# A change to a kernel

A Trainium2 kernel in raw Bass. Each change is traced through the code before it is run; then its result is given, and at the end why.

## The inputs

From the reference program:

~~~python
kernel_name = 'mk_gnn_resnorm_d4_gnn_r32_5cd20b'
~~~

The reference program's inputs, by name, type and shape:

~~~text
x: float32 [3125, 64]
src: int32 [103125]
dst: int32 [103125]
edge_attr_3: float32 [103125, 3]
edge_attr_32: float32 [103125, 32]
L0_gnn_W1: float32 [64, 64]
L0_gnn_a_src1: float32 [4, 16]
L0_gnn_a_dst1: float32 [4, 16]
L0_gnn_b1: float32 [64]
L0_gnn_W2: float32 [64, 64]
L0_gnn_a_src2: float32 [1, 64]
L0_gnn_a_dst2: float32 [1, 64]
L0_gnn_b2: float32 [64]
L1_gnn_q1_w: float32 [64, 64]
L1_gnn_q1_b: float32 [64]
L1_gnn_k1_w: float32 [64, 64]
L1_gnn_k1_b: float32 [64]
L1_gnn_v1_w: float32 [64, 64]
L1_gnn_v1_b: float32 [64]
L1_gnn_e1_w: float32 [32, 64]
L1_gnn_s1_w: float32 [64, 64]
L1_gnn_s1_b: float32 [64]
L1_gnn_q2_w: float32 [64, 64]
L1_gnn_q2_b: float32 [64]
L1_gnn_k2_w: float32 [64, 64]
L1_gnn_k2_b: float32 [64]
L1_gnn_v2_w: float32 [64, 64]
L1_gnn_v2_b: float32 [64]
L1_gnn_e2_w: float32 [32, 64]
L1_gnn_s2_w: float32 [64, 64]
L1_gnn_s2_b: float32 [64]
L1_gnn_skip_w: float32 [128, 64]
L1_gnn_skip_b: float32 [64]
L2_gnn_Wd1: float32 [3, 64]
L2_gnn_bd1: float32 [64]
L2_gnn_g1: float32 [64]
L2_gnn_b1: float32 [64]
L2_gnn_Wd2: float32 [64, 64]
L2_gnn_bd2: float32 [64]
L2_gnn_g2: float32 [64]
L2_gnn_b2: float32 [64]
L2_gnn_W1: float32 [64, 64]
L2_gnn_W2: float32 [64, 64]
L2_gnn_W3: float32 [64, 64]
~~~

## The kernel

This version passes the check below. Parts that the changes do not touch are left out, as marked.

~~~python
import numpy as np
import concourse.bass as bass
from concourse import mybir
from contextlib import ExitStack
N, E, D = 3125, 103125, 64
NP, NT = 125, 25
T = 128
J = 4
W = J * T
G = 102
U = 3
B = 6
assert B % U == 0 and G % B == 0
S = G * W
EP = 2 * S
TILES = EP // T
# ... lines 17 to 20 left out
MLP_IN = ["gat1", "gat2"]
KINDS = ["gat1", "gat2", "tc1", "tc2", "pt", "gc1", "gc2"]
CI, CB, CM, CN = 0, 128, 256, 320
# ... lines 24 to 36 left out
def build(nc, a):
    f32, bf16, i32 = mybir.dt.float32, mybir.dt.bfloat16, mybir.dt.int32
    ALU, ACT, AX = mybir.AluOpType, mybir.ActivationFunctionType, mybir.AxisListType.X
    ds = bass.ds
    on_axis0 = lambda ap: bass.IndirectOffsetOnAxis(ap=ap, axis=0)
    ctx = ExitStack()
    def sb(name, shape, dt=f32):
        return ctx.enter_context(nc.sbuf_tensor(name, shape, dt))
    def dram(name, shape, dt=f32):
        return nc.dram_tensor(name, shape, dt, kind="Internal").ap()
    sems = {}
    def sem(name):
        if name not in sems:
            sems[name] = ctx.enter_context(nc.semaphore(name))
        return sems[name]
    def need(eng, name, value):
        if not isinstance(value, int) or value > 0:
            eng.wait_ge(sem(name), value)
    with ctx:
# ... lines 56 to 58 left out
        flags = dram("flags", [G, 2, 2 * W], bf16)
        ends = dram("ends", [EP, 128])
        ends3 = dram("ends3", [EP, 64])
        dist = dram("dist", [G, 128, W])
        starts_d = dram("starts_d", [N + 1])
        cst = sb("cst", [128, CW])
        ident, bones = cst[:, CI:CI + 128], cst[:, CB:CB + 128]
# ... lines 66 to 68 left out
        X = sb("X", [NP, NT, D])
        H = sb("H", [NP, NT, D])
        scratch = [sb(f"scratch{i}", [128, NT, D]) for i in range(3)]
        tmp, SK = [t[0:NP] for t in scratch[0:2]], scratch[2][0:NP]
# ... lines 73 to 76 left out
        h1T = sb("h1T", [65, NT, NP])
# ... lines 78 to 81 left out
        st1 = [sb(f"st{i}", [NP, NT]) for i in range(4)]
        idx_end = sb("idx_end", [NP, NT], i32)
        idx_a = sb("idx_a", [NP, NT], i32)
        idx_b = sb("idx_b", [NP, NT], i32)
        idx_t = sb("idx_t", [NP, NT], i32)
        midd = sb("midd", [64, 2], i32)
        cross = sb("cross", [64, 1])
        crossb = sb("crossb", [64, 1])
        wc = {"gat1": sb("wc_gat1", [65, 192]), "gat2": sb("wc_gat2", [65, 192]),
              "tc1": sb("wc_tc1", [65, 256]), "tc2": sb("wc_tc2", [65, 256]), "pt": sb("wc_pt", [65, 192])}
        wT = sb("wT", [64, 2, 64])
        avec = sb("avec", [64, 4])
        amat = sb("amat", [64, 2, 192])
        skw = sb("skw", [65, 2, 64])
        we = [sb(f"we{i}", [64, 128]) for i in range(2)]
# ... lines 97 to 103 stand in the diff
        ix = [sb(f"ix{i}", [128, 2 * J], i32) for i in range(U)]
        xd = [sb(f"xd{i}", [128, J, 2, 64]) for i in range(U)]
        fl = [sb(f"fl{i}", [128, 2 * W], bf16) for i in range(U)]
        ea = [sb(f"ea{i}", [128, W]) for i in range(U)]
        ex = [sb(f"ex{i}", [128, W]) for i in range(U)]
        sr = sb("sr", [128, W])
        sl = sb("sl", [128, W])
        M = [sb(f"M{i}", [128, W + 1]) for i in range(U)]
        arg = sb("arg", [128, 2 * W])
        ap = sb("ap", [128, 2 * W])
        pv = sb("pv", [128, W])
        num = [sb(f"num{i}", [128, W]) for i in range(U)]
        den = [sb(f"den{i}", [128, W]) for i in range(U)]
        O = [sb(f"O{i}", [128, 2, J, 128]) for i in range(U)]
        O3 = [o[:, :, :, 0:64] for o in O]
        mg = sb("mg", [128, 3])
        mgb = sb("mgb", [64, 3])
        mw = sb("mw", [64, 6])
        parity = sb("parity", [64, 2])
        ps = [ctx.enter_context(nc.psum_tensor(f"ps{i}", [128, 512], f32)) for i in range(8)]
        pX, pS, pV, pR, pN, pD = ps[0], ps[1], ps[2:5], ps[5], ps[6], ps[7]
        flat = lambda t: t.rearrange("p t c -> p (t c)")
        bc = lambda t: t.unsqueeze(2).to_broadcast([NP, NT, 64])
        class Chain:
            def __init__(self, name):
                self.eng, self.sem, self.n = None, sem(name), 0
            def __call__(self, instruction):
                self.n += 1
                instruction.then_inc(self.sem, 1)
                self.eng.wait_ge(self.sem, self.n)
        node_chain = Chain("vector_chain")
        def dve_chain(dve):
# ... lines 136 to 250 stand in the diff
            return KINDS.index(kind)
        def base(kind):
            return G * (int(kind[-1]) - 1) if kind.startswith("gc") else G * order(kind)
        def count(kind, it, c):
# ... lines 255 to 260 stand in the diff
            return 2 if kind.startswith("gc") else 4 if kind.startswith("gat") else 5
        def loads_before(kind):
# ... lines 263 to 273 stand in the diff
        def pass_sp(sp, kind):
            gc = kind.startswith("gc")
            if not gc:
                sp.wait_ge(sem(f"{kind}_spread"), 16 * 2 * NT)
            def step(it, c, first, last):
                s = c % U
                g = B * it + c
                n = count(kind, it, c)
                if kind in MLP_IN and c % 2 == 0:
                    mlp_load(sp, kind, it, c)
                need(sp, f"{kind}_gathered{s}", 2 * J * 16 * lap(it, c))
                sp.dma_start(ix[s][:, :], a["src_g"][ds(g, 1), :, :].rearrange("a p j -> p (a j)")) \
                    .then_inc(sem(f"indices{s}"), 16)
                loaded = sem(f"loaded{s}")
                if gc:
                    need(sp, "gc_summed", n - U)
                    for h in range(2):
                        sp.dma_start(fl[s][64 * h:64 * h + 64, 0:W],
                                     flags[ds(g, 1), h, 0:W].to_broadcast([64, W])).then_inc(loaded, 16)
                    return
                need(sp, "shifted", n - U)
                need(sp, "values_turned", n - U)
                for h in range(2):
                    sp.dma_start(fl[s][64 * h:64 * h + 64, :], flags[ds(g, 1), h, :].to_broadcast([64, 2 * W])) \
                        .then_inc(loaded, 16)
                sv = spread.rearrange("(c g j p) f -> c g p j f", c=2, g=G, j=J)
                for h in range(2):
                    sp.dma_start(xd[s][:, :, h, :], sv[h, ds(g, 1)].rearrange("a p j f -> p (a j) f")) \
                        .then_inc(loaded, 16)
                if kind in ("tc1", "tc2"):
                    sp.dma_start(ea[s][0:64, :], a["ea32"][ds(g, 1), :, :].rearrange("a p j -> p (a j)")) \
                        .then_inc(loaded, 16)
# ... lines 306 to 312 stand in the diff
            def step(it, c, first, last):
                s = c % U
                pool.wait_ge(sem(f"indices{s}"), 16 * (uses(kind, it, c) + 1))
                need(pool, "gc_turned" if gc else "values_turned", count(kind, it, c) - U)
                if not isinstance(it, int):
                    pool.nop(nofuse=True)
                for h in range(2):
                    for j in range(J):
                        k = h * J + j
                        src = table3 if gc else table
                        to = Gt[s][:, j, 0, 64 * h:64 * h + 64] if gc else Gt[s][:, j, h, :]
# ... lines 324 to 330 stand in the diff
            ek = 128 if kind == "pt" else 64
            VS = 2 if gat else U
            def turn(out, s, half, signal):
                if edge is not None:
                    pe.matmul(out[:, :], edge[0:ek, :], ea[s][0:ek, :], start=True, stop=False)
                for j in range(J):
                    rows = Gt[s][:, j, :, :].rearrange("p c f -> p (c f)")[:, half:256:2]
                    cols = out[:, T * j:T * j + T]
                    if edge is None:
                        last = pe.transpose(cols, rows, ident)
                    else:
                        last = pe.matmul(cols, rows, ident, start=False, stop=(j == J - 1))
                last.then_inc(sem(signal), 1)
            def turn_targets(it, c):
                s = c % U
                n = count(kind, it, c)
                pe.wait_ge(sem(f"loaded{s}"), loads_before(kind) + 16 * nload(kind) * (lap(it, c) + 1))
                need(pe, "spread_out", n - 1)
                for j in range(J):
                    last = pe.transpose(pX[:, T * j:T * j + T],
                                        xd[s][:, j, :, :].rearrange("p c f -> p (c f)"), ident)
                last.then_inc(sem("targets_turned"), 1)
            def turn_sources(it, c):
                s = c % U
                n = count(kind, it, c)
                pe.wait_ge(sem(f"{kind}_gathered{s}"), 2 * J * 16 * (lap(it, c) + 1))
                need(pe, "combined", n - 1)
                turn(pS, s, 0, "logits_turned")
                need(pe, "weighed", n - VS)
                turn(pV[c % VS], s, 1, "values_turned")
            def score(it, c):
# ... lines 362 to 364 left out
                need(pe, "arguments", n - 1)
                pe.matmul(pR[:, :], bones8[:, :], sr[:, :], start=True, stop=True).then_inc(sem("scored"), 1)
            def turn_back(it, c):
# ... lines 368 to 370 left out
                need(pe, "evacuated", n - 1)
                for j in range(J):
                    out, part = pD[:, T * j:T * j + T], den[s][:, T * j:T * j + T]
                    if gat:
                        pe.matmul(out, part, even, start=True, stop=False)
                        pe.matmul(out, M[s][:, T * j + 1:T * j + T + 1], odd, start=False, stop=True)
                    else:
                        pe.transpose(out, part, ident)
                pe.wait_ge(sem("numerated"), n)
                for j in range(J):
                    last = pe.transpose(pN[:, T * j:T * j + T], num[s][:, T * j:T * j + T], ident)
                last.then_inc(sem("turned_back"), 1)
            def step(it, c, first, last):
                s = c % U
                if not last:
# ... lines 386 to 402 stand in the diff
        def sum_pe(pe, kind):
            def turn_back(it, c):
                s = c % U
                n = count(kind, it, c)
                pe.wait_ge(sem("gc_summed"), n)
                need(pe, "gc_evacuated", n - 1)
                for j in range(J):
                    last = pe.transpose(pN[:, T * j:T * j + T], num[s][:, T * j:T * j + T], ident)
                last.then_inc(sem("gc_back"), 1)
            def step(it, c, first, last):
                s = c % U
                n = count(kind, it, c)
                pe.wait_ge(sem(f"{kind}_gathered{s}"), 2 * J * 16 * (lap(it, c) + 1))
                need(pe, "gc_summed", n - U)
                for j in range(J):
                    turned = pe.transpose(pV[s][:, T * j:T * j + T], Gt[s][:, j, 0, :], ident)
                turned.then_inc(sem("gc_turned"), 1)
                if not first:
                    turn_back(it, c - 1)
            walk(pe, step)
            turn_back(0, G - 1)
        def merge_states(dve, kind, gc):
            chain = dve_chain(dve)
            if gc:
                dve.wait_ge(sem("gc_summed"), base(kind) + G)
                chain(dve.tensor_copy(mg[:, 1:2], num[U - 1][:, W - 1:W]))
            else:
                dve.wait_ge(sem("numerated"), base(kind) + G)
                dve.wait_ge(sem("denominated"), base(kind) + G)
# ... lines 432 to 434 left out
            dve.sem_inc(sem("last"), 1)
            dve.wait_ge(sem("moved"), 16 * (order(kind) + 1))
# ... lines 437 to 439 left out
            else:
# ... lines 441 to 445 left out
                dve.wait_ge(sem("merge_exp"), order(kind) + 1)
# ... lines 447 to 452 left out
                if kind.startswith("gat"):
# ... lines 454 to 457 left out
        def sum_dve(dve, kind):
            def step(it, c, first, last):
# ... lines 460 to 463 left out
                need(dve, "gc_back", n - U)
                need(dve, "gc_summed", n - 1)
                dve.tensor_tensor_scan(num[s][:, :], fl[s][:, 0:W], pV[s][:, :], num[s - 1][:, W - 1:W],
                                       ALU.mult, ALU.add).then_inc(sem("gc_summed"), 1)
            walk(dve, step)
            merge_states(dve, kind, True)
        def pass_dve(dve, kind):
            tc, gat = kind in ("tc1", "tc2"), kind.startswith("gat")
            tc_base = base(kind) - base("tc1")
            logit = pR if tc else sl if gat else sr
# ... lines 474 to 480 left out
            def step(it, c, first, last):
# ... lines 482 to 488 left out
                if not last:
                    spread_targets(it, c + 1)
                if gat:
# ... lines 492 to 494 left out
                if not first:
                    weigh(it, c - 1)
                if gat:
                    need(dve, "turned_back", n - U)
                dve.tensor_copy(M[s][:, 0:1], M[s - 1][:, W:W + 1]).then_inc(sem("max_carried"), 1)
                if tc:
                    dve.wait_ge(sem("scored"), n - base("tc1"))
                elif gat:
                    dve.wait_ge(sem("logits"), n)
                else:
                    dve.wait_ge(sem("combined"), n)
                dve.tensor_tensor_scan(M[s][:, 1:W + 1], new, logit[:, :], M[s - 1][:, W:W + 1],
                                       ALU.add, ALU.max).then_inc(sem("maxima"), 1)
                if not first:
                    sum_denominators(it, c - 1)
                dve.wait_ge(sem("max_carried"), n)
                dve.wait_ge(sem("maxima"), n)
                need(dve, "exponentiated", n - 1)
# ... lines 513 to 525 stand in the diff
                dve.wait_ge(sem("exponentiated"), n)
                dve.wait_ge(sem("values_turned"), n)
                need(dve, "numerated", n - 1)
                values = pV[c % (2 if gat else U)]
                dve.tensor_tensor(pv[:, :], ap[:, W:2 * W], values[:, :], ALU.mult) \
                    .then_inc(sem("weighed"), 1)
            def sum_denominators(it, c):
                s = c % U
                n = count(kind, it, c)
                need(dve, "turned_back", n - U)
                need(dve, "denominated", n - 1)
                dve.tensor_tensor_scan(den[s][:, :], ap[:, 0:W], ap[:, W:2 * W], den[s - 1][:, W - 1:W],
                                       ALU.mult, ALU.add).then_inc(sem("denominated"), 1)
            def sum_numerators(it, c):
                s = c % U
                dve.wait_ge(sem("weighed"), count(kind, it, c))
# ... lines 542 to 548 stand in the diff
            if gat:
                mlp_tail_dve(dve, kind)
        def pass_act(act, kind):
            gc, gat = kind.startswith("gc"), kind.startswith("gat")
            w = 64 if gc else 128
            to = (ends3 if gc else ends).rearrange("(c g j p) f -> c g p j f", c=2, g=G, j=J)
            def exponentiate(it, c):
                s = c % U
                n = count(kind, it, c)
                act.wait_ge(sem("arguments"), n)
                act.wait_ge(sem("decays"), n)
                need(act, "denominated", n - 1)
                need(act, "numerated", n - 1)
                act.activation(ap[:, :], arg[:, :], ACT.Exp).then_inc(sem("exponentiated"), 1)
            def evacuate(it, c):
                s = c % U
                n = count(kind, it, c)
                act.wait_ge(sem("gc_back" if gc else "turned_back"), n)
                need(act, f"stored{s}", 32 * uses(kind, it, c))
                o = sem("gc_evacuated" if gc else "evacuated")
                for k, bank in enumerate([pN] if gc else [pN, pD]):
                    kept = act.activation(O[s][:, :, :, 64 * k:64 * k + 64],
                                          bank[:, :].rearrange("p (j c f) -> p c j f", j=J, c=2), ACT.Copy)
                kept.then_inc(o, 1)
                act.wait_ge(o, n)
                for h in range(2):
                    act.dma_start(to[h, ds(B * it + c, 1)].rearrange("a p j f -> p (a j) f"), O[s][:, h, :, 0:w]) \
                        .then_inc(sem(f"stored{s}"), 16)
            def step(it, c, first, last):
                s = c % U
                if gc:
# ... lines 580 to 592 stand in the diff
                act.activation(mw[:, 2:4], mw[:, 2:4], ACT.Exp).then_inc(sem("merge_exp"), 1)
            if gat:
                mlp_tail_act(act, kind)
        def merge_sp(sp, kind):
            gc = kind.startswith("gc")
            sp.wait_ge(sem("last"), order(kind) + 1)
            sp.dma_start(mgb[:, :], mg[64:128, :]).then_inc(sem("moved"), 16)
            sp.wait_ge(sem("merged"), order(kind) + 1)
            for s in range(U):
                sp.wait_ge(sem(f"stored{s}"), 32 * (G // U) * (order(kind) + 1))
            if gc:
                sp.dma_start(ends3[S - 1, :].rearrange("(f a) -> f a", a=1), mw[:, 4:5]) \
                    .then_inc(sem("row_merged"), 16)
            else:
# ... lines 607 to 617 left out
        def scatter_pool(pool, kind):
            pool.wait_ge(sem("tabled"), NT * (order(kind) + 1))
# ... lines 620 to 625 left out
        def tables_sp(sp, kind):
            sp.wait_ge(sem("tabled"), NT * (order(kind) + 1))
# ... lines 628 to 632 left out
        def turns_before(kind, tag):
            done = [(k, g) for k in SOFT for g in (("x", "h2") if k == "tc2" else ("x",))]
            return len(CH) * done.index((kind, tag))
        def turn_nodes_pe(pe, kind, x, tag):
            b = turns_before(kind, tag)
            for k, (t0, m) in enumerate(CH):
                if k >= 2:
                    pe.wait_ge(sem("nodes_kept"), b + k - 1)
                for i in range(m):
                    last = pe.transpose(ps[7 * (k % 2)][0:64, NP * i:NP * i + NP], x[:, t0 + i, :], ident[0:NP, 0:NP])
                last.then_inc(sem("nodes_turned"), 1)
# ... lines 644 to 650 left out
        def tables_pe(pe, kind, x, to):
# ... lines 652 to 655 left out
            for t in range(NT):
                if t >= 2:
                    pe.wait_ge(sem("tabled"), NT * order(kind) + t - 1)
                pe.matmul(ps[5 + t % 2][0:NP, 0:w.shape[1]], to[:, t, :], w[:, :], start=True, stop=True) \
                    .then_inc(sem("multiplied"), 1)
        def tables_dve(dve, kind):
            w = wc[kind].shape[1]
            for t in range(NT):
                dve.wait_ge(sem("multiplied"), NT * order(kind) + t + 1)
# ... lines 665 to 668 left out
        def layer_norm(c, dve, kind, x):
            c(dve.tensor_reduce(st1[0][:, :], x[:, :, :], AX, ALU.add))
            c(dve.tensor_scalar(st1[0][:, :], st1[0][:, :], -1.0 / D, None, ALU.mult))
# ... lines 672 to 674 left out
            c(dve.tensor_scalar(st1[0][:, :], st1[0][:, :], 1.0 / D, EPS, ALU.mult, ALU.add))
            dve.sem_inc(sem("variances"), 1)
            dve.wait_ge(sem("deviations"), NORMS.index(kind) + 1)
            c(dve.reciprocal(st1[1][:, :], st1[1][:, :]))
            c(dve.tensor_tensor(x[:, :, :], x[:, :, :], bc(st1[1][:, :]), ALU.mult))
        def sqrt_act(act, kind, tag):
            if tag == "std":
                act.wait_ge(sem("variances"), NORMS.index(kind) + 1)
# ... lines 683 to 686 left out
        def divide(c, dve, kind, out):
            dve.wait_ge(sem("taken"), 16 * NT * (order(kind) + 1))
# ... lines 689 to 691 left out
        def add_self_loops(c, dve, kind):
# ... lines 693 to 697 left out
            dve.wait_ge(sem("taken"), 16 * NT * (order(kind) + 1))
# ... lines 699 to 701 left out
            for k in range(2):
                c(dve.tensor_tensor(pairs(SK[:, :, :])[:, :, :, k], packed[:, :, :, 1],
                                    has[:, :].unsqueeze(2).to_broadcast([NP, NT, 32]), ALU.mult))
# ... lines 705 to 710 left out
            dve.wait_ge(sem("loop_exps"), 2 * (order(kind) + 1))
# ... lines 712 to 721 left out
        def post_dve(dve, kind):
            c = dve_chain(dve)
            nxt = KINDS[KINDS.index(kind) + 1] if kind != "gc2" else "out"
            if kind == "gat1":
                add_self_loops(c, dve, kind)
                c(dve.tensor_tensor(H[:, :, :], H[:, :, :],
                                    bias[:, 0:1, :].to_broadcast([NP, NT, 64]), ALU.add))
# ... lines 729 to 734 left out
            elif kind == "gat2":
                add_self_loops(c, dve, kind)
                c(dve.tensor_tensor(H[:, :, :], H[:, :, :],
                                    bias[:, 1:2, :].to_broadcast([NP, NT, 64]), ALU.add))
# ... lines 739 to 764 left out
            else:
                dve.wait_ge(sem("taken"), 16 * NT * (order(kind) + 1))
# ... lines 767 to 777 left out
        def post_act(act, kind):
            if kind.startswith("gat"):
                act.wait_ge(sem("loop_args"), order(kind) + 1)
                for t in (tmp[0], SK):
                    act.activation(t[:, :, :], t[:, :, :], ACT.Exp).then_inc(sem("loop_exps"), 1)
            if kind == "gat1":
                act.wait_ge(sem("elu_arg"), 1)
                act.activation(tmp[1][:, :, :], tmp[0][:, :, :], ACT.Exp).then_inc(sem("elu_exp"), 1)
# ... lines 786 to 791 left out
        def post_pe(pe, kind):
# ... lines 793 to 797 left out
            for t in range(NT):
# ... lines 799 to 801 left out
                pe.matmul(out, h1T[0:64, t, :], skw[0:64, 0, :], start=True, stop=False)
                pe.matmul(out, xT[:, t, :], skw[:, 1, :], start=False, stop=True).then_inc(sem("skipped"), 1)
        node_in = {"gat1": (X, xT), "gat2": (H, xT), "tc1": (X, xT), "tc2": (H, h1T), "pt": (X, xT)}
        DI = TT[:, :, :].rearrange("p t c -> p (t c)").bitcast(i32)
        cur, prv = DI[0:G, 0:2 * W], DI[0:G, 2 * W:4 * W]
# ... lines 807 to 811 left out
        fbuf = O[0][0:G, :, :, :].rearrange("p c j f -> p (c j f)").bitcast(bf16)
        def setup_sp(sp):
# ... lines 814 to 823 left out
            load(heads_i, a["heads"].unsqueeze(0).to_broadcast([NP, TILES]))
            load(midd[:, :], a["mid"].unsqueeze(0).to_broadcast([64, 2]))
# ... lines 826 to 829 left out
            row = lambda v: v.rearrange("(a f) -> a f", a=1)
            for k, v in enumerate(["L0_gnn_a_src1", "L0_gnn_a_dst1", "L0_gnn_a_src2", "L0_gnn_a_dst2"]):
                load(avec[:, k:k + 1], col(a[v].rearrange("h c -> (h c)")))
            for k in (1, 2):
                w = wc[f"tc{k}"]
                for i, q in enumerate("kvqs"):
                    load(w[0:64, 64 * i:64 * i + 64], a[f"L1_gnn_{q}{k}_w"][:, :])
                    load(w[64:65, 64 * i:64 * i + 64], row(a[f"L1_gnn_{q}{k}_b"]))
                for c in range(2):
                    load(we[k - 1][DE * c:DE * c + DE, 64 * c:64 * c + 64], a[f"L1_gnn_e{k}_w"][:, :])
                load(bias[:, k - 1, :], a[f"L0_gnn_b{k}"].unsqueeze(0).to_broadcast([NP, 64]))
            load(skw[0:64, 0, :], a["L1_gnn_skip_w"][0:64, :])
            load(skw[0:64, 1, :], a["L1_gnn_skip_w"][64:128, :])
            load(skw[64:65, 1, :], row(a["L1_gnn_skip_b"]))
            for i, q in enumerate(["W2", "W3", "W1"]):
                load(wc["pt"][0:64, 64 * i:64 * i + 64], a[f"L2_gnn_{q}"][:, :])
            for c in range(2):
                load(wd1[3 * c:3 * c + 3, 64 * c:64 * c + 64], a["L2_gnn_Wd1"][:, :])
                load(wd1[6:7, 64 * c:64 * c + 64], row(a["L2_gnn_bd1"]))
                load(wd2[64 * c:64 * c + 64, 64 * c:64 * c + 64], a["L2_gnn_Wd2"][:, :])
                for i, q in enumerate(["g1", "b1", None, "g2", "b2"]):
                    if q:
                        load(pv4[64 * c:64 * c + 64, i:i + 1], col(a[f"L2_gnn_{q}"]))
                load(bd2row[:, 64 * c:64 * c + 64], row(a["L2_gnn_bd2"]))
            assert n[0] == 16 * LOADS, n[0] // 16
# ... lines 855 to 862 left out
            sp.dma_start(starts_d[N:N + 1].unsqueeze(0), ecol[:, :]).then_inc(sem("starts_out"), 16)
# ... lines 864 to 869 left out
        ecol = sb("ecol", [1, 1])
        def setup_pool(pool):
            pool.wait_ge(sem("tile_index"), 1)
            for t in range(NT):
                pool.indirect_dma_start(out=rows_i[:, t, :], out_offset=None, in_=a["dst_rows"][:, :],
                                        in_offset=on_axis0(idx_t[:, t:t + 1])).then_inc(sem("rows_in"), 16)
        def setup_pe(pe):
            pe.wait_ge(sem("amat_made"), 1)
            for k in range(2):
                pe.matmul(ps[6][0:64, 192 * k:192 * k + 192], wT[:, k, :], amat[:, k, :], start=True, stop=True) \
                    .then_inc(sem("gat_weights"), 1)
            pe.matmul(ps[7][:, 0:1], bd2row[:, :], cst[0:1, CI:CI + 1], start=True, stop=True) \
                .then_inc(sem("bd2_turned"), 1)
        def setup_dve(dve):
# ... lines 884 to 891 stand in the diff
                dve.memset(w[64:65, :], 0.0)
            dve.memset(ecol[:, :], float(E))
            for s in (ex[U - 1], num[U - 1], den[U - 1], M[U - 1]):
                dve.memset(s[:, :], 0.0)
            dve.memset(mg[:, :], 0.0)
            dve.memset(epsc[:, :], EPS)
# ... lines 898 to 903 stand in the diff
                    block = amat[:, k, 128 * i:128 * i + 64]
                    mask = bones[0:64, 0:64] if k else hmask
                    c(dve.tensor_scalar(block, mask, avec[:, 2 * k + i:2 * k + i + 1], None, ALU.mult))
            c(dve.tensor_reduce(parity[:, 0:1], even[0:64, :], AX, ALU.add))
            c(dve.tensor_reduce(parity[:, 1:2], odd[0:64, :], AX, ALU.add))
            c(dve.tensor_scalar(bones8[:, :], bones, float(D) ** -0.5, None, ALU.mult))
            for t, p in ((wd1, 7), (wd2, 128), (bd2row, 1)):
                v = t[:, :].rearrange("p (c f) -> p c f", c=2)
                c(dve.tensor_reduce(mcol[0:p, :], v, AX, ALU.add))
                c(dve.tensor_scalar(mcol[0:p, :], mcol[0:p, :], -1.0 / D, None, ALU.mult))
                c(dve.tensor_tensor(v, v, mcol[0:p, :].unsqueeze(2).to_broadcast([p, 2, 64]), ALU.add))
            c(dve.tensor_scalar(wc["pt"][0:64, 0:64], wc["pt"][0:64, 0:64], -1.0, None, ALU.mult))
            dve.sem_inc(sem("amat_made"), 1)
            for k in range(2):
                dve.wait_ge(sem("gat_weights"), 2)
                c(dve.tensor_copy(wc[f"gat{k + 1}"][0:64, :], ps[6][0:64, 192 * k:192 * k + 192]))
            dve.wait_ge(sem("bd2_turned"), 1)
            c(dve.tensor_copy(pv4[:, 2:3], ps[7][:, 0:1]))
# ... lines 922 to 937 left out
            c(dve.tensor_tensor(R[:, :, :], R[:, :, :], nid.unsqueeze(2).to_broadcast([NP, NT, 128]), ALU.is_lt))
            c(dve.tensor_reduce(starts[:, :], R[:, :, :], AX, ALU.add))
            c(dve.scalar_tensor_tensor(starts[:, :], st1[0][:, :], float(T), starts[:, :], ALU.mult, ALU.add))
# ... lines 941 to 959 left out
            def place(out, value, keep):
# ... lines 961 to 967 left out
            place(idx_a, t1[:, :], t2[:, :])
            c(dve.tensor_scalar(t1[:, :], endsn[:, :], -1.0, float(3 * S), ALU.mult, ALU.add))
            c(dve.tensor_scalar(t2[:, :], endsn[:, :], float(S), None, ALU.is_gt))
            place(idx_b, t1[:, :], t2[:, :])
# ... lines 972 to 977 left out
        def _(sp):
            setup_sp(sp)
            for kind in KINDS:
# ... lines 981 to 986 left out
                if kind == "pt":
                    for q in range(U):
                        sp.wait_ge(sem(f"mlp_stored{q}"), 16 * (G // U))
# ... lines 990 to 995 left out
        def _(pool):
# ... lines 997 to 1005 left out
        def _(pe):
# ... lines 1007 to 1013 left out
        def _(dve):
# ... lines 1015 to 1021 left out
        def _(act):
# ... lines 1023 to 1028 left out
WEIGHTS = (["L0_gnn_" + w for w in ("a_src1", "a_dst1", "b1", "a_src2", "a_dst2", "b2")]
           + [f"L1_gnn_{w}{k}_{p}" for k in (1, 2) for w in "qkvs" for p in "wb"]
           + ["L1_gnn_e1_w", "L1_gnn_e2_w", "L1_gnn_skip_w", "L1_gnn_skip_b"]
           + ["L2_gnn_" + w for w in ("Wd1", "bd1", "g1", "b1", "Wd2", "bd2", "g2", "b2", "W1", "W2", "W3")])
def lay_out(inputs):
    f = {k: np.asarray(v) for k, v in inputs.items()}
    def streams(v, pad):
        v = np.concatenate([v, np.full((EP - E,) + v.shape[1:], pad, v.dtype)])
        return np.stack([v[:S], v[S:][::-1]])
    src = streams(f["src"], 0).reshape(2, G, J, T)
    dst = np.concatenate([f["dst"], np.full(EP - E, N, f["dst"].dtype)])
    both = streams(f["dst"], N)
    arrays = {
        "x": f["x"],
        "consts": shape_constants(),
        "src_g": np.ascontiguousarray(src.transpose(1, 3, 0, 2).reshape(G, T, 2 * J)),
        "dst_s": np.ascontiguousarray(np.concatenate([np.full((2, 1), -1, both.dtype), both], 1)),
        "dst_rows": dst.reshape(TILES, T),
        "heads": np.ascontiguousarray(dst[::T]),
        "mid": np.ascontiguousarray(dst[S - 1:S + 1]),
        "w1t": np.ascontiguousarray(f["L0_gnn_W1"].T),
        "w2t": np.ascontiguousarray(f["L0_gnn_W2"].T),
    }
    for name, key, k in (("ea32", "edge_attr_32", DE), ("ea3", "edge_attr_3", 3)):
        v = streams(f[key], 0).reshape(2, G, W, k)
        arrays[name] = np.ascontiguousarray(v.transpose(1, 0, 3, 2).reshape(G, 2 * k, W))
# ... lines 1055 to 1057 left out
def kernel(**inputs):
# ... lines 1059 to 1066 left out
    a["out"] = nc.dram_tensor("out_0", (N, D), mybir.dt.float32, kind="ExternalOutput").ap()
# ... lines 1068 to 1070 left out
~~~

## The check

Each version is built for the chip and then run in the instruction-level simulator with its race detector on. The run must end, and the outputs must be finite and agree with the reference within bounds. A version can fail by a data race, a semaphore race, a deadlock, NaN or inf, wrong values, a read of memory that it has not written, or a refusal by the build. The simulator fills memory that was never written with NaN and refuses most reads of bytes that still belong to an earlier tile. The race detector takes semaphore waits and drains, with what follows from them, as order. Queue order serves between TensorE's matmuls and transposes, except in the row-tile case below; on another engine it does not order a compute instruction's write after an earlier compute instruction's read, whatever the distance. It also counts as data races, when nothing orders them, two engines on one PSUM bank and 32-partition quadrant, reads included; two matmuls from different row tiles of one tiling mode into one bank and quadrant; and two Pool instructions in which different Q7 cores both read or both write the same 16 partitions, the cores being counted from each operand's start partition. A wait on an engine's compute instruction covers its earlier compute instructions. Most reads of SBUF or PSUM bytes last written under another tensor's name are refused, padding included.

## Change 1, to the kernel above

~~~diff
--- before.py
+++ after.py
@@ -97,7 +97,7 @@
         bias = sb("bias", [NP, 2, 64])
         wd1 = sb("wd1", [7, 128])
         wd2 = sb("wd2", [128, 128])
-        pv4 = sb("pv4", [128, 5])
+        pv4 = sb("pv4", [128, 6])
         mcol = sb("mcol", [128, 2])
         epsc = sb("epsc", [128, 1])
         Gt = [sb(f"Gt{i}", [128, J, 2, 128]) for i in range(U)]
@@ -136,115 +136,184 @@
             node_chain.eng = dve
             return node_chain
         MG = G // 2
-        LAG = 5
-        TAIL = [MG - 2, MG - 1]
-        assert G % 4 == 2 and MG % U == 0
-        mu, mvar = pR, pV[2]
-        ring = [scratch[i][:, :, :].rearrange("p t c -> p (t c)")[:, W * j:W * j + W]
-                for i in range(2) for j in range(3)]
-        msq, root = [scratch[2][:, :, :].rearrange("p t c -> p (t c)")[:, W * j:W * j + W] for j in range(2)]
-        mx = ea
-        def mlp_layer(it, c):
-            k, b = c % 2, (c - LAG * (c % 2)) // 2
-            loop = not isinstance(it, int)
-            return (k, it, b) if c >= 0 and (b >= 0 or loop) else None
-        def mlp_count(kind, it, b):
-            return MG * order(kind) + B // 2 * it + b + 1
+        LAG = 7
+        K = 2 * J
+        BATCHES = G // U + 1
+        LATE = [m for m in range(G, 2 * (MG - 1) + LAG + 1) if m % 2]
+        assert MG % U == 0 and len(LATE) == U and LAG >= 2 * U + 1
+        mu = mspread = pR
+        mv = pV[2][:, 0:2 * U * K]
+        rootT = pV[2][0:U * K, 128:256]
+        parts = lambda t: [t[:, :, :].rearrange("p t c -> p (t c)")[:, W * j:W * j + W] for j in range(3)]
+        ring = parts(scratch[0]) + parts(scratch[1])
+        first = parts(scratch[2])
+        second = [t[:, :] for t in ea]
+        early = h1T[0:64, :, :].rearrange("p t c -> p (t c)")
+        mx = [early[0:7, W * j:W * j + W] for j in range(U)]
+        picks = early[0:U * K, U * W:U * W + 64 * U * K]
+        msq = sb("msq", [128, W])
+        root = sb("root", [128, U * K])
+        roots = sb("roots", [U * K, 128])
+        def mlp_here(it, m):
+            return not isinstance(it, int) or m in LATE or (0 <= m < G and not (m % 2 and m < LAG))
+        def mlp_before(kind, it, m):
+            m = m // 2 if m < LAG else G - U + LATE.index(m) if m in LATE else m - U
+            return G * order(kind) + B * it + m
+        def mlp_done(kind, it, m):
+            return mlp_before(kind, it, m) + 1
+        def mlp_group(it, m):
+            return (m - LAG * (m % 2)) // 2
         def mlp_lap(kind, it, b):
             return MG // U * order(kind) + it + b // U
-        def mlp_slot(k, b):
-            return (2 * b + LAG * k) % (2 * U)
-        def all_before(eng, name, kind, k, it, b):
-            other = b - (LAG + 1) // 2 if k == 0 else b + LAG // 2
-            if other >= MG:
-                other = MG - 1
-            need(eng, f"{name}{k}", mlp_count(kind, it, b - 1))
-            need(eng, f"{name}{1 - k}", mlp_count(kind, it, other))
+        def batch_before(kind, it, i):
+            return BATCHES * order(kind) + B // U * it + i
+        def batch_layers(it, i):
+            return LATE if i == BATCHES - 1 else [m for m in range(U * i, U * i + U) if mlp_here(it, m)]
+        def batch_columns(m):
+            i, place = (BATCHES - 1, LATE.index(m)) if m in LATE else (m // U, m % U)
+            return i, K * (U * (i % 2) + place), K * place
         def mlp_load(sp, kind, it, c):
             b = c // 2
             q = b % U
-            need(sp, "mlp_product0", mlp_count(kind, it, b - U))
+            if b >= U or order(kind) > 0:
+                sp.wait_ge(sem("mlp_products"), mlp_done(kind, it, c - 2 * U))
             g = MG * order(kind) + B // 2 * it + b
-            sp.dma_start(mx[q][0:6, 0:W], a["ea3"][ds(g, 1), :, :].rearrange("a p j -> p (a j)")) \
+            sp.dma_start(mx[q][0:6, :], a["ea3"][ds(g, 1), :, :].rearrange("a p j -> p (a j)")) \
                 .then_inc(sem(f"mlp_in{q}"), 16)
-        def mlp_product(pe, kind, k, it, b):
-            q, n = b % U, mlp_count(kind, it, b)
-            if k == 0:
-                pe.wait_ge(sem(f"mlp_in{q}"), 16 * (mlp_lap(kind, it, b) + 1))
+        def mlp_product(pe, kind, it, m):
+            b = mlp_group(it, m)
+            if m % 2:
+                pe.wait_ge(sem("mlp_gelus"), mlp_done(kind, it, m - LAG))
+                w, x = wd2[:, :], first[b % U]
             else:
-                pe.wait_ge(sem("mlp_gelu0"), n)
-            all_before(pe, "mlp_scaled", kind, k, it, b)
-            w, x = (wd2[:, :], ring[mlp_slot(0, b)]) if k else (wd1[:, :], mx[q][0:7, 0:W])
-            pe.matmul(mu[:, :], w, x, start=True, stop=True).then_inc(sem(f"mlp_product{k}"), 1)
-        def mlp_variance(pe, kind, k, it, b):
-            pe.wait_ge(sem(f"mlp_squared{k}"), mlp_count(kind, it, b))
-            all_before(pe, "mlp_logged", kind, k, it, b)
-            pe.matmul(mvar[:, :], bones, msq, start=True, stop=True).then_inc(sem(f"mlp_variance{k}"), 1)
-        def mlp_root(act, kind, k, it, b):
-            n = mlp_count(kind, it, b)
-            act.wait_ge(sem(f"mlp_product{k}"), n)
-            all_before(act, "mlp_variance", kind, k, it, b)
-            if k:
-                act.activation(msq, mu[:, :], ACT.Square, bias=pv4[:, 2:3]).then_inc(sem("mlp_squared1"), 1)
-            else:
-                act.activation(msq, mu[:, :], ACT.Square).then_inc(sem("mlp_squared0"), 1)
-            act.wait_ge(sem(f"mlp_variance{k}"), n)
-            all_before(act, "mlp_scaled", kind, k, it, b)
-            act.activation(root, mvar[:, :], ACT.Ln, bias=epsc[:, :], scale=1.0 / D) \
-                .then_inc(sem(f"mlp_logged{k}"), 1)
-            act.wait_ge(sem(f"mlp_logged{k}"), n)
-            act.activation(root, root, ACT.Exp, scale=-0.5).then_inc(sem(f"mlp_rooted{k}"), 1)
-        def mlp_scale(dve, kind, k, it, b):
-            dve.wait_ge(sem(f"mlp_rooted{k}"), mlp_count(kind, it, b))
-            out = ring[mlp_slot(k, b)]
-            if k:
-                need(dve, f"mlp_stored{b % U}", 16 * mlp_lap(kind, it, b))
-                dve.scalar_tensor_tensor(out, mu[:, :], pv4[:, 2:3], root, ALU.add, ALU.mult) \
-                    .then_inc(sem("mlp_scaled1"), 1)
-            else:
-                need(dve, "mlp_product1", mlp_count(kind, it, b - U))
-                dve.tensor_tensor(out, mu[:, :], root, ALU.mult).then_inc(sem("mlp_scaled0"), 1)
-        def mlp_gelu(act, kind, k, it, b):
-            n = mlp_count(kind, it, b)
-            act.wait_ge(sem(f"mlp_scaled{k}"), n)
-            y = ring[mlp_slot(k, b)]
-            act.activation(y, y, ACT.Gelu, scale=pv4[:, 3 * k:3 * k + 1],
-                           bias=pv4[:, 1 + 3 * k:2 + 3 * k]).then_inc(sem(f"mlp_gelu{k}"), 1)
-        def mlp_store(act, kind, it, b):
-            act.wait_ge(sem("mlp_gelu1"), mlp_count(kind, it, b))
-            g = MG * order(kind) + B // 2 * it + b
-            act.dma_start(dist[ds(g, 1), :, :].rearrange("a p j -> p (a j)"), ring[mlp_slot(1, b)]) \
-                .then_inc(sem(f"mlp_stored{b % U}"), 16)
-        def mlp_gelus(act, kind, it, c):
-            layers = [mlp_layer(it, c - i) for i in range(U, 0, -1)]
-            for layer in layers:
-                if layer:
-                    mlp_gelu(act, kind, *layer)
-            for layer in layers:
-                if layer and layer[0]:
-                    mlp_store(act, kind, *layer[1:])
+                pe.wait_ge(sem(f"mlp_in{b % U}"), 16 * (mlp_lap(kind, it, b) + 1))
+                w, x = wd1[:, :], mx[b % U]
+            need(pe, "mlp_kept", mlp_before(kind, it, m))
+            pe.matmul(mu[:, :], w, x, start=True, stop=True).then_inc(sem("mlp_products"), 1)
+        def mlp_keep(act, kind, it, m):
+            act.wait_ge(sem("mlp_products"), mlp_done(kind, it, m))
+            u = ring[m % (2 * U)]
+            act.activation(u, mu[:, :], ACT.Identity, bias=pv4[:, 2 if m % 2 else 5:3 if m % 2 else 6]) \
+                .then_inc(sem("mlp_kept"), 1)
+            act.wait_ge(sem("mlp_kept"), mlp_done(kind, it, m))
+            need(act, "mlp_variances", mlp_before(kind, it, m))
+            act.activation(msq[:, :], u, ACT.Square).then_inc(sem("mlp_squared"), 1)
+        def mlp_variance(pe, kind, it, m):
+            i, column, _ = batch_columns(m)
+            pe.wait_ge(sem("mlp_squared"), mlp_done(kind, it, m))
+            need(pe, "mlp_logged", batch_before(kind, it, i - 1))
+            for j in range(J):
+                last = pe.matmul(mv[:, column + 2 * j:column + 2 * j + 2], msq[:, T * j:T * j + T],
+                                 bones[:, 0:128:64], start=True, stop=True)
+            last.then_inc(sem("mlp_variances"), 1)
+        def batch_roots(act, kind, it, i):
+            n = batch_before(kind, it, i)
+            act.wait_ge(sem("mlp_variances"), mlp_done(kind, it, batch_layers(it, i)[-1]))
+            need(act, "mlp_roots_turned", n)
+            act.activation(root[:, :], mv[:, K * U * (i % 2):K * U * (i % 2) + K * U], ACT.Ln,
+                           bias=epsc[:, :], scale=1.0 / D).then_inc(sem("mlp_logged"), 1)
+            act.wait_ge(sem("mlp_logged"), n + 1)
+            act.activation(root[:, :], root[:, :], ACT.Exp, scale=-0.5).then_inc(sem("mlp_rooted"), 1)
+        def batch_turn(pe, kind, it, i):
+            n = batch_before(kind, it, i)
+            pe.wait_ge(sem("mlp_rooted"), n + 1)
+            need(pe, "mlp_roots_kept", n)
+            pe.transpose(rootT, root[:, :], ident).then_inc(sem("mlp_roots_turned"), 1)
+        def batch_keep(dve, kind, it, i):
+            dve.wait_ge(sem("mlp_roots_turned"), batch_before(kind, it, i) + 1)
+            need(dve, "mlp_spread", mlp_before(kind, it, batch_layers(it, i)[0]))
+            dve.tensor_copy(roots[:, :], rootT).then_inc(sem("mlp_roots_kept"), 1)
+        def mlp_spread(pe, kind, it, m, product):
+            i, _, row = batch_columns(m)
+            pe.wait_ge(sem("mlp_roots_kept"), batch_before(kind, it, i) + 1)
+            pe.wait_ge(sem("mlp_kept"), mlp_done(kind, it, product))
+            need(pe, "mlp_scaled", mlp_before(kind, it, m))
+            for j in range(J):
+                r = row + 2 * j
+                last = pe.matmul(mspread[:, T * j:T * j + T], picks[:, 64 * r:64 * r + 128], roots[:, :],
+                                 start=True, stop=True)
+            last.then_inc(sem("mlp_spread"), 1)
+        def mlp_scale(dve, kind, it, m):
+            u = ring[m % (2 * U)]
+            dve.wait_ge(sem("mlp_spread"), mlp_done(kind, it, m))
+            dve.tensor_tensor(u, u, mspread[:, :], ALU.mult).then_inc(sem("mlp_scaled"), 1)
+        def mlp_gelus(act, kind, it, i):
+            layers = batch_layers(it, i)
+            for m in layers:
+                b, k = mlp_group(it, m), m % 2
+                act.wait_ge(sem("mlp_scaled"), mlp_done(kind, it, m))
+                if k and (b >= U or order(kind) > 0):
+                    act.wait_ge(sem(f"mlp_stored{b % U}"), 16 * mlp_lap(kind, it, b))
+                act.activation((second if k else first)[b % U], ring[m % (2 * U)], ACT.Gelu,
+                               scale=pv4[:, 3 * k:3 * k + 1], bias=pv4[:, 1 + 3 * k:2 + 3 * k]) \
+                    .then_inc(sem("mlp_gelus"), 1)
+            for m in layers:
+                if m % 2:
+                    b = mlp_group(it, m)
+                    act.wait_ge(sem("mlp_gelus"), mlp_done(kind, it, m))
+                    act.dma_start(dist[ds(MG * order(kind) + B // 2 * it + b, 1), :, :]
+                                  .rearrange("a p j -> p (a j)"), second[b % U]) \
+                        .then_inc(sem(f"mlp_stored{b % U}"), 16)
+        def mlp_due(it, m):
+            m = m - U - 1
+            return m if mlp_here(it, m) else None
+        def mlp_step_pe(pe, kind, it, c, place):
+            if place == 0 and c > 0 and mlp_here(it, c - 1):
+                mlp_variance(pe, kind, it, c - 1)
+            if place == 2 and c % U == 1 and c > U:
+                batch_turn(pe, kind, it, c // U - 1)
+            if place == (2 if c % U == 1 else 1) and mlp_due(it, c) is not None:
+                mlp_spread(pe, kind, it, mlp_due(it, c), last_layer(it, c - 1))
+            if place == 2 and mlp_here(it, c):
+                if mlp_due(it, c) is not None:
+                    pe.wait_ge(sem("mlp_scaled"), mlp_done(kind, it, mlp_due(it, c)))
+                mlp_product(pe, kind, it, c)
+        def last_layer(it, m):
+            while not mlp_here(it, m):
+                m -= 1
+            return m
+        def mlp_step_act(act, kind, it, c):
+            if c % U == 0 and c > U:
+                mlp_gelus(act, kind, it, c // U - 2)
+            if c % U == 0 and c > 0:
+                batch_roots(act, kind, it, c // U - 1)
+            if mlp_here(it, c):
+                mlp_keep(act, kind, it, c)
+        def mlp_step_dve(dve, kind, it, c, place):
+            if c % U == 1 and c > U and place == 1:
+                batch_keep(dve, kind, it, c // U - 1)
+            if place == (c % U == 1) and mlp_due(it, c) is not None:
+                mlp_scale(dve, kind, it, mlp_due(it, c))
         def mlp_tail_pe(pe, kind):
-            mlp_variance(pe, kind, *mlp_layer(0, G - 1))
-            for b in TAIL:
-                mlp_product(pe, kind, 1, 0, b)
-                mlp_variance(pe, kind, 1, 0, b)
+            full = G // U - 1
+            mlp_variance(pe, kind, 0, G - 1)
+            mlp_spread(pe, kind, 0, G - U - 1, G - 1)
+            batch_turn(pe, kind, 0, full)
+            for m in batch_layers(0, full):
+                mlp_spread(pe, kind, 0, m, G - 1)
+            pe.wait_ge(sem("mlp_scaled"), mlp_done(kind, 0, G - 1))
+            for m in LATE:
+                mlp_product(pe, kind, 0, m)
+                mlp_variance(pe, kind, 0, m)
+            batch_turn(pe, kind, 0, full + 1)
+            for m in LATE:
+                mlp_spread(pe, kind, 0, m, LATE[-1])
         def mlp_tail_act(act, kind):
-            left = [mlp_layer(0, c) for c in range(G - 1 - (G - 2) % U, G)]
-            for layer in left:
-                mlp_gelu(act, kind, *layer)
-            for layer in left:
-                if layer[0]:
-                    mlp_store(act, kind, *layer[1:])
-            for b in TAIL:
-                mlp_root(act, kind, 1, 0, b)
-            for b in TAIL:
-                mlp_gelu(act, kind, 1, 0, b)
-            for b in TAIL:
-                mlp_store(act, kind, 0, b)
+            full = G // U - 1
+            batch_roots(act, kind, 0, full)
+            mlp_gelus(act, kind, 0, full - 1)
+            mlp_gelus(act, kind, 0, full)
+            for m in LATE:
+                mlp_keep(act, kind, 0, m)
+            batch_roots(act, kind, 0, full + 1)
+            mlp_gelus(act, kind, 0, full + 1)
         def mlp_tail_dve(dve, kind):
-            mlp_scale(dve, kind, *mlp_layer(0, G - 1))
-            for b in TAIL:
-                mlp_scale(dve, kind, 1, 0, b)
+            full = G // U - 1
+            mlp_scale(dve, kind, 0, G - U - 1)
+            for i in (full, full + 1):
+                batch_keep(dve, kind, 0, i)
+                for m in batch_layers(0, i):
+                    mlp_scale(dve, kind, 0, m)
             for q in range(U):
                 dve.wait_ge(sem(f"mlp_stored{q}"), 16 * (MG // U) * (order(kind) + 1))
         def order(kind):
@@ -255,6 +324,8 @@
             return base(kind) + B * it + c + 1
         def lap(it, c):
             return B // U * it + c // U
+        def head(kind):
+            return 2 * B if kind in MLP_IN else B
         def rows_merged(kind):
             return sum(1 if k.startswith("gc") else 2 for k in KINDS[:order(kind) + 1])
         def nload(kind):
@@ -263,11 +334,11 @@
             return 16 * (G // U) * sum(nload(k) for k in KINDS[:order(kind)])
         def uses(kind, it, c):
             return (G // U) * order(kind) + lap(it, c)
-        def walk(eng, step):
-            for c in range(B):
+        def walk(eng, step, head=B):
+            for c in range(head):
                 step(0, c, c == 0, False)
-            with eng.Fori(0, G // B - 2) as it:
-                for c in range(B, 2 * B):
+            with eng.Fori(0, (G - B - head) // B) as it:
+                for c in range(head, head + B):
                     step(it, c, False, False)
             for c in range(G - B, G):
                 step(0, c, False, c == G - 1)
@@ -306,7 +377,7 @@
                 if kind == "pt":
                     sp.dma_start(ea[s][:, :], dist[ds(g, 1), :, :].rearrange("a p j -> p (a j)")) \
                         .then_inc(loaded, 16)
-            walk(sp, step)
+            walk(sp, step, head(kind))
         def pass_pool(pool, kind):
             gc = kind.startswith("gc")
             pool.wait_ge(sem("tables_written"), 16 * (order(kind) + 1))
@@ -324,7 +395,7 @@
                         pool.indirect_dma_start(out=to, out_offset=None, in_=src[:, :],
                                                 in_offset=on_axis0(ix[s][:, k:k + 1])) \
                             .then_inc(sem(f"{kind}_gathered{s}"), 16)
-            walk(pool, step)
+            walk(pool, step, head(kind))
         def pass_pe(pe, kind):
             gat = kind.startswith("gat")
             edge = None if gat else ident if kind == "pt" else we[int(kind == "tc2")]
@@ -386,17 +457,18 @@
                     turn_targets(it, c + 1)
                 if kind in ("tc1", "tc2"):
                     score(it, c)
-                if gat and mlp_layer(it, c - 1):
-                    mlp_variance(pe, kind, *mlp_layer(it, c - 1))
+                if gat:
+                    mlp_step_pe(pe, kind, it, c, 0)
+                    mlp_step_pe(pe, kind, it, c, 1)
                 if not last:
                     turn_sources(it, c + 1)
                 if not first:
                     turn_back(it, c - 1)
-                if gat and mlp_layer(it, c):
-                    mlp_product(pe, kind, *mlp_layer(it, c))
+                if gat:
+                    mlp_step_pe(pe, kind, it, c, 2)
             turn_targets(0, 0)
             turn_sources(0, 0)
-            walk(pe, step)
+            walk(pe, step, head(kind))
             turn_back(0, G - 1)
             if gat:
                 mlp_tail_pe(pe, kind)
@@ -513,13 +585,15 @@
                 dve.tensor_tensor(arg[:, W:2 * W], logit[:, :], M[s][:, 1:W + 1], ALU.subtract) \
                     .then_inc(sem("arguments"), 1)
                 dve.tensor_tensor(arg[:, 0:W], M[s][:, 0:W], new, ALU.add).then_inc(sem("shifted"), 1)
+                if gat:
+                    mlp_step_dve(dve, kind, it, c, 0)
                 if not first:
                     sum_numerators(it, c - 1)
                 dve.wait_ge(sem("shifted"), n)
                 dve.tensor_tensor(arg[:, 0:W], arg[:, 0:W], M[s][:, 1:W + 1], ALU.subtract) \
                     .then_inc(sem("decays"), 1)
-                if gat and mlp_layer(it, c - 1):
-                    mlp_scale(dve, kind, *mlp_layer(it, c - 1))
+                if gat:
+                    mlp_step_dve(dve, kind, it, c, 1)
             def weigh(it, c):
                 s = c % U
                 n = count(kind, it, c)
@@ -542,7 +616,7 @@
                 dve.tensor_tensor_scan(num[s][:, :], ap[:, 0:W], pv[:, :], num[s - 1][:, W - 1:W],
                                        ALU.mult, ALU.add).then_inc(sem("numerated"), 1)
             spread_targets(0, 0)
-            walk(dve, step)
+            walk(dve, step, head(kind))
             for part in (weigh, sum_denominators, sum_numerators):
                 part(0, G - 1)
             merge_states(dve, kind, False)
@@ -580,13 +654,11 @@
                     evacuate(it, c)
                     return
                 exponentiate(it, c)
-                if gat and c % U == 1:
-                    mlp_gelus(act, kind, it, c)
                 if not first:
                     evacuate(it, c - 1)
-                if gat and mlp_layer(it, c):
-                    mlp_root(act, kind, *mlp_layer(it, c))
-            walk(act, step)
+                if gat:
+                    mlp_step_act(act, kind, it, c)
+            walk(act, step, head(kind))
             if not gc:
                 evacuate(0, G - 1)
                 act.wait_ge(sem("merge_arg"), order(kind) + 1)
@@ -884,8 +956,10 @@
             c = dve_chain(dve)
             for t in (xT, h1T):
                 dve.memset(t[64:65, :, :], 1.0)
-            for t in mx:
-                dve.memset(t[0:32, 0:W], 1.0)
+            for x in mx:
+                dve.memset(x, 1.0)
+            dve.memset(pV[2][:, :], 0.0)
+            dve.memset(pv4[:, 5:6], 0.0)
             for t in (we[0], we[1], wd1, wd2):
                 dve.memset(t[:, :], 0.0)
             for w in (wc["gat1"], wc["gat2"], wc["pt"]):
@@ -898,6 +972,8 @@
             c(dve.memset(arg[:, :], 0.0))
             dve.sem_inc(sem("cleared"), 1)
             dve.wait_ge(sem("setup_loaded"), 16 * LOADS)
+            c(dve.tensor_copy(picks.rearrange("p (r f) -> p r f", f=64),
+                              ident[0:U * K, 0:U * K].unsqueeze(2).to_broadcast([U * K, U * K, 64])))
             for k in range(2):
                 c(dve.tensor_copy(amat[:, k, 64:128], ident[0:64, 0:64]))
                 for i in range(2):
~~~

### Trace

1. The hunks in order.
   - `pv4` grows to 6 columns.
   - The MLP helpers are replaced. `LAG` becomes 7, `K` 8, `BATCHES` 35 and `LATE` [103, 105, 107].
   - In PSUM, `mu` and `mspread` share `pR`. `mv` is `pV[2][:, 0:48]` and `rootT` is `pV[2][0:24, 128:256]`.
   - In SBUF, `ring` and `first` sit in scratch, `second` in `ea`, and `mx` and `picks` in `h1T`. `msq`, `root` and `roots` are new.
   - The semaphores become `mlp_in{q}`, `mlp_products`, `mlp_kept`, `mlp_squared`, `mlp_variances`, `mlp_logged`, `mlp_rooted`, `mlp_roots_turned`, `mlp_roots_kept`, `mlp_spread`, `mlp_scaled`, `mlp_gelus` and `mlp_stored{q}`.
   - `head` and `walk` peel 12 steps for gat kinds. The PE, DVE and ACT steps call the new hooks.
   - Setup fills `mx`, `pV[2]`, `pv4[:, 5:6]` and `picks`.

2. Does `walk` still cover every step? For gat kinds the head is c = 0..11. The loop has (102-6-12)/6 = 14 trips over c = 12..17, reaching 6*13+17 = 95. The tail is 96..101. Other kinds get 15 trips, as before. Coverage is complete.

3. Are the layer counts consistent? Head layers 0, 2, 4, 6 have before-values 0, 1, 2, 3. Layer 7 gives 7-3 = 4, 101 gives 98, and `LATE` gives 99, 100, 101, so each gat kind has 102 layers. In the loop m = 6 gives 6//2 = 3, equal to 6-3, so `6*it` adds correctly. Parities and slots (`m % 6`, `i % 2`) are unchanged by six steps. For gat2, `mlp_load` with c-6 = -6 waits for 102-3+1 = 100 products; gat1 ends at 102, so the wait is met.

4. Are the new operands legal and initialised? `picks` spans columns 1536..3071 of 3125 in `h1T`. The last slice begins at 64*22 and ends at 1536 within `picks`. The matmul has K = 24, M = 128 and N = 128. The variance matmul has two moving columns, `bones[:, 0:128:64]`. Unused `mv` columns are zeroed by `dve.memset(pV[2][:, :], 0.0)`, so `Ln` with the eps bias stays finite. `mx` row 6 keeps 1.0. No refusal or NaN appears here.

5. `pR`: can the product, keep, spread and scale meet? A spread waits `mlp_kept` of the latest product. A product waits `mlp_scaled` of the spread due in the same step, and also `mlp_kept` of earlier layers. At c = 7 nothing is due (m = 3), but product 6 already waited for the scale of layer 2. At c = 9 (due m = 5) product 8 had waited for layer 4. `pR` holds.

6. `pV[2]`: does ACT's `Ln` meet PE variance writes? `Ln` of batch i runs at c = 3i+3, before `mlp_keep` of that step on ACT. The next batch's variance waits `mlp_squared`, and a wait on that later ACT instruction covers the `Ln`. Against DVE's read of `rootT` for batch i-1 at c = 3i+1, ACT has waited `arguments` of step 3i+3, which DVE issues later. Both pairs are ordered.

7. `pV[2]` again: is DVE's `dve.tensor_copy(roots[:, :], rootT)` ordered before PE's next variance write? Ordinarily, at c % 3 == 1, PE runs `batch_turn` and then `mlp_spread`, whose `pe.wait_ge(sem("mlp_roots_kept"), ...)` closes it. At c = 4, due m = 0 supplies that spread.
   At c = 7, `mlp_due` gives m = 3, which `mlp_here(0, 3)` rejects: it is odd, below 7 and not in `LATE`. So PE issues `batch_turn(..., 1)` and then `mlp_product(..., 7)` with no wait on `mlp_roots_kept`.

8. Following that place. PE's step 8 begins with `turn_targets(9)`, waiting on `loaded0` and `spread_out` for step 8. DVE performs `spread_targets(it, c + 1)` for 8 early in its step 7, before its `batch_keep` at place 1. The `loaded0` chain comes from SP, whose wait `shifted` n-U reaches only step 6. Then place 0 runs `mlp_variance(..., 7)`.
   - It waits `mlp_squared` done(7) = 5. ACT's square follows `exponentiate(7)`, which waits `arguments` and `decays` of step 7.
   - DVE issues `decays` immediately before `mlp_step_dve(..., 1)`, so that wait does not cover the copy.
   - It also waits `mlp_logged` for batch_before(i-1) = 1, an ACT event.
   - `turn_sources`, with its `combined` wait, comes after place 0.

   So PE's write to `pV[2]` columns 16..23 on 128 partitions, quadrant 0 included (layer 7: i = 2, place 1, column 8*(0+1) = 8, which corrects those columns to 8..15), and DVE's read of `rootT` in quadrant 0 of that bank have no order. The PSUM page of the Trainium skill says different columns of one bank and quadrant still collide. This is a PSUM conflict at gat1 steps 7 and 8, and again in gat2.

9. `second` = `ea`: is the gelu write ordered after the earlier store's read? The only guard is `if k and (b >= U or order(kind) > 0)`. In the loop `mlp_gelus` runs at c = 12 (i = 2, m = 6, 7, 8) and c = 15 (i = 3, m = 9, 10, 11). The odd layers are 7, 9, 11, with local b = 0, 1, 2. The test sees local b rather than 3*it + b, so in gat1 (order 0) the wait is never emitted in any trip.
   At it = 1, group 3's gelu overwrites `ea[0]`, which the DMA of group 0 reads.

10. Does another wait close step 9? ACT also waits on `stored{s}` for later DMAs from its own queue. The DMA page of the Trainium skill says completion is not FIFO per issuing engine, although a full 16-engine increment follows earlier writes on those engines. The check takes semaphore waits as order, and no `mlp_stored` wait is met in the gat1 loop. The old code used `need` with a register value, which always waited. This is a second data race, somewhat dependent on how the check treats that DMA queue.

11. Deadlock: at c = 4, `batch_keep` on DVE waits `mlp_roots_turned`. PE reaches it at place 2 after `turn_sources` and `turn_back(3)`, whose inputs DVE has already issued. The spread at place 2 then waits `mlp_roots_kept`, and DVE scales next at place 1. No cycle shows. In the tail PE turns batch 33 after spreading layer 98, and DVE scales 98 first, so the order agrees.

12. Weighing: counts, shapes, `pR` and progress hold. Step 7's missing wait at c = 7 is met first, in the peeled head of gat1, and rests on printed lines. The dropped `mlp_stored` wait in the gat1 loop is a second, independent fault of the same class. The forecast is a data race.

Verdict before the run: it fails with a data race (chance of passing: 9 in 100).

### Result

The version failed with a data race.

~~~text
PsumBankConflict: PSUM bank conflict (core 0): PE WRITE(ps4) and the earlier DVE READ(ps4) both use PSUM bank 4, partitions 0-31, and nothing orders them: the earlier instruction is DVE instruction #275 and engine PE is only synchronized with DVE instructions through #274.
Prior Instruction I-13612 : DVE TensorCopy wait:S[mlp_spread]>=2 out=[dt.float32@roots_set:[[128, 24], [1, 128]]] in=[dt.float32@ps4_set+128:[[512, 24], [1, 128]]]  update:S[mlp_roots_kept]++1
Current Instruction I-8038 :  PE Matmult wait:S[mlp_logged]>=1 out=[dt.float32@ps4_set+8:[[512, 128], [1, 2]]] in=[dt.float32@cst_set+128:[[601, 128], [64, 2]], dt.float32@msq_set:[[512, 128], [1, 128]]] start_tensor_calc=True stop_tensor_calc=True tile_size=(128, 128) tile_position=(0, 0) 
~~~

## Trying a fix

Step 7, followed in step 8: `mlp_spread>=2` marks the DVE copy of batch 1; PE's `mlp_logged>=1` and `ps4_set+8` mark layer 7's variance. `batch_turn` itself must wait for that copy. Step 9's guard drops a needed `mlp_stored` wait as well; `need` restores it.

~~~diff
--- before.py
+++ after.py
@@ -220,4 +220,5 @@
             need(pe, "mlp_roots_kept", n)
             pe.transpose(rootT, root[:, :], ident).then_inc(sem("mlp_roots_turned"), 1)
+            pe.wait_ge(sem("mlp_roots_kept"), n + 1)
         def batch_keep(dve, kind, it, i):
             dve.wait_ge(sem("mlp_roots_turned"), batch_before(kind, it, i) + 1)
@@ -243,6 +244,6 @@
                 b, k = mlp_group(it, m), m % 2
                 act.wait_ge(sem("mlp_scaled"), mlp_done(kind, it, m))
-                if k and (b >= U or order(kind) > 0):
-                    act.wait_ge(sem(f"mlp_stored{b % U}"), 16 * mlp_lap(kind, it, b))
+                if k:
+                    need(act, f"mlp_stored{b % U}", 16 * mlp_lap(kind, it, b))
                 act.activation((second if k else first)[b % U], ring[m % (2 * U)], ACT.Gelu,
                                scale=pv4[:, 3 * k:3 * k + 1], bias=pv4[:, 1 + 3 * k:2 + 3 * k]) \
~~~

The wait after each transpose puts all later PE writes to `pV[2]` behind the DVE copy. Only c = 7 gains a new stall, and DVE reaches that copy with `mlp_spread` already at 2, so no cycle arises. The store wait asks for 16 times the earlier stores, 0 on the first trip. A further race in the left-out parts or between gat kinds remains the main risk; a pass is likelier than not. Chance of passing: 77 in 100.

The patched version passed the check.

The pass confirms the pair of edits, not each alone, and nothing was run on a chip. The `batch_turn` wait cures the fault and gives up the overlap of layer 7's product with the copy. "a needed `mlp_stored` wait" is false: `stored{s}` waits already give that order, so the second edit is redundant. "0 on the first trip" holds in gat1; gat2 asks for 272. No other place needs mending.

## Why change 1 failed

The deciding rule, from the check, is that two engines' accesses to one PSUM bank and 32-partition quadrant need an order between them, whatever the columns. Before the change, PE wrote `pV[2]` and ACT read it in a gat pass; DVE did not touch it there, so the `mlp_logged` waits were enough. On a chip, an overlap raises `PSUM_COLLISION` and can corrupt the read. Whether it overlaps there was not run.

The trace in hindsight. Steps 7 and 8 decided it, down to layer 7 and the `decays` boundary.

Step 8 first says "columns 16..23"; the value is 8..15, corrected there and confirmed by `ps4_set+8`.

Step 10's "This is a second data race", repeated in step 12 as an "independent fault", is false. At it = 1, c = 12, `evacuate(it, c - 1)` waits `stored2` >= 32*5 = 160. That includes the `evacuate` store of gat1's step 14, issued after group 0's `dist` DMA on the same queue. Both span 128 partitions, so k = 16, and the Trainium skill's DMA page makes each increment land after earlier writes from its engine. The patched version adds the `mlp_stored` wait there all the same, so its pass does not test this point; the printed waits do.

The repeat in gat2 was not run by itself.

To carry over. When peeled steps skip some layers, check whether a skipped hook carried the only wait between one engine's PSUM read and another engine's next write to that bank and quadrant, even at other columns.
